# A change to a kernel

A Trainium2 kernel in raw Bass. Each change is traced through the code before it is run; then its result is given, and at the end why.

## The inputs

The reference program's inputs, by name, type and shape:

~~~text
x: float32 [8, 256, 256]
ctx_2048: float32 [8, 64, 256]
mask_BxS2_bk0: bool [8, 64]
L0_ffn_up_kernel: float32 [256, 1024]
L0_ffn_up_bias: float32 [1024]
L0_ffn_down_kernel: float32 [1024, 256]
L0_ffn_down_bias: float32 [256]
L1_xattn_wq: float32 [256, 2048]
L1_xattn_wk: float32 [256, 512]
L1_xattn_wv: float32 [256, 512]
L1_xattn_wo: float32 [2048, 256]
L1_xattn_wk_ctx: float32 [256, 512]
L1_xattn_wv_ctx: float32 [256, 512]
L1_xattn_q_norm_w: float32 [128]
L1_xattn_k_norm_w: float32 [128]
L1_ffn_w_fc: float32 [1024, 256]
L1_ffn_w_proj: float32 [256, 1024]
~~~

## The kernel

This version passes the check below. Parts that the changes do not touch are left out, as marked.

~~~python
from contextlib import ExitStack
import concourse.bass as bass
from concourse import mybir
P = 128
F32 = mybir.dt.float32
BF16 = mybir.dt.bfloat16
FP16 = mybir.dt.float16
U8 = mybir.dt.uint8
U32 = mybir.dt.uint32
ALU = mybir.AluOpType
ACT = mybir.ActivationFunctionType
AX = mybir.AxisListType.X
NB, S, D = 8, 256, 256
T = 64
DH = D // P
TT = S // P
# ... lines 17 to 19 left out
REP = NH // NG
NP = NH // 2
LN_EPS, RMS_EPS = 1e-5, 1e-6
# ... lines 23 to 29 left out
def part(eng, sem, value):
    if not isinstance(value, int) or value > 0:
        eng.wait_ge(sem, value)
class Link:
    def __init__(self, eng, sem, base=0):
        self.eng, self.sem, self.base, self.n = eng, sem, base, 0
    def __call__(self, ins):
        self.n += 1
        ins.then_inc(self.sem, 1)
        self.eng.wait_ge(self.sem, self.base + self.n)
class Search:
    CH = 512
# ... lines 42 to 44 left out
    def __init__(self, nc, sb, sem, name, first):
        self.nc, self.sb, self.first = nc, sb, first
        self.loaded, self.ticked, self.neared, self.scaled, self.off, self.squared, self.summed, self.chosen = (
            sem(f"{name}_{x}") for x in ("shrink_loaded", "ticked", "neared", "scaled", "off", "squared",
# ... lines 49 to 58 left out
    def tick(self, act, b, u):
        n = self.UNITS * b + u
        act.wait_ge(self.loaded, b + 1)
        part(act, self.summed, n - 1)
        self.nc.scalar.activation(self.slot(u), self.mag(u), ACT.Identity, bias=self.sb["magic"][:, 0:1],
                                  scale=self.sb["cur"][:, 1]).then_inc(self.ticked, 1)
# ... lines 65 to 68 left out
    def distance(self, pool, b, u):
        n = self.UNITS * b + u
        pool.wait_ge(self.neared, n + 1)
        pool.sem_inc(self.gate, 1)
# ... lines 73 to 75 left out
        self.nc.gpsimd.tensor_tensor(self.slot(u), self.slot(u), self.mag(u), ALU.subtract).then_inc(self.off, 1)
    def square(self, act, b, u):
        act.wait_ge(self.off, self.UNITS * b + u + 1)
        self.nc.scalar.activation(self.slot(u), self.slot(u), ACT.Square).then_inc(self.squared, 1)
    def total(self, dve, b, u, link):
        n = self.UNITS * b + u
        nc, sb = self.nc, self.sb
# ... lines 83 to 86 left out
        if u == self.UNITS - 1:
# ... lines 88 to 92 left out
            nc.vector.scalar_tensor_tensor(sb["best"][:], sb["upd"][:], sb["cur"][:, 0], sb["best"][:],
                                           ALU.mult, ALU.add).then_inc(self.chosen, 1)
            dve.wait_ge(self.chosen, b + 1)
def block_a(nc, dr, sb, ex):
    with ExitStack() as ctx:
        def local(name, shape, dt):
            return ctx.enter_context(nc.sbuf_tensor(f"a_{name}", shape, dt))
        def sem(name):
            return ctx.enter_context(nc.semaphore(name))
# ... lines 102 to 115 left out
        CH = 512
# ... lines 117 to 143 left out
        shifted, dve_link, pool_link = sem("shifted"), sem("a_dve_link"), sem("a_pool_link")
# ... lines 145 to 148 left out
        def _(sp):
# ... lines 150 to 161 left out
            sp.dma_start(sb["X"][:], dr["x"].rearrange("b (t p) d -> p (b t) d", p=P)).then_inc(ld_x, 16)
# ... lines 163 to 172 left out
        def _(act):
# ... lines 174 to 178 left out
            nc.scalar.copy(wc_hi[:], stage_c.rearrange("p h g i d -> p h (g i d)")).then_inc(hi_done, 1)
# ... lines 180 to 188 left out
            act.dma_start(sb["norms"][:, 0], dr["q_norm"].partition_broadcast(P)).then_inc(ld_tab, 16)
            act.dma_start(sb["norms"][:, 1], dr["k_norm"].partition_broadcast(P)).then_inc(ld_tab, 16)
# ... lines 191 to 194 left out
            for h in range(DH):
                act.wait_ge(rows_t, h + 1)
                nc.scalar.copy(sb["ctxT_hi"][:, h], p_ctx[h][:]).then_inc(ctx_hi_done, 1)
            act.wait_ge(ld_ctx, 16)
            nc.scalar.copy(sb["ctx_hi"][:], ctx_keys).then_inc(hi_done, 1)
# ... lines 200 to 208 left out
            for u, (r, gp) in enumerate(units):
# ... lines 210 to 214 left out
                nc.scalar.copy(vf_hi[:, r, 2 * gp:2 * gp + 2, :], p_kv[u % 2][:, :, 1, :]).then_inc(kv_act, 1)
# ... lines 216 to 219 left out
            nc.scalar.copy(sb["wq_hi"][:], stage_q).then_inc(hi_done, 1)
            act.wait_ge(ld_kv, 64)
            nc.scalar.copy(sb["wkv_hi"][:], stage_kv.rearrange("p h g i d -> p h (g i d)")).then_inc(hi_done, 1)
# ... lines 223 to 227 left out
            nc.scalar.copy(sb["wo_hi"][:], stage_q.rearrange("p h (k n) -> p (h k) n", n=D)).then_inc(hi_done, 1)
            act.wait_ge(ld_tab, 16 * 7)
        @block.gpsimd
        def _(pool):
            link = Link(pool, pool_link)
            nc.gpsimd.memset(sb["magic"][:], MAGIC)
            nc.gpsimd.memset(sb["neghalf"][:], -0.5).then_inc(half_set, 1)
            pool.wait_ge(half_set, 1)
            pool.wait_ge(hi_done, 1)
            nc.gpsimd.tensor_tensor(wc_lo[:], stage_c.rearrange("p h g i d -> p h (g i d)"), wc_hi[:],
                                    ALU.subtract).then_inc(lo_done, 1)
# ... lines 239 to 242 left out
                link(nc.gpsimd.tensor_tensor(krms[:, u % 2], kvar[:, u % 2], sb["neghalf"][:, 0:2], ALU.pow))
# ... lines 244 to 257 left out
            nc.gpsimd.tensor_tensor(sb["wq_lo"][:], stage_q, sb["wq_hi"][:], ALU.subtract).then_inc(lo_done, 1)
            pool.wait_ge(hi_done, 4)
            nc.gpsimd.tensor_tensor(sb["wkv_lo"][:], stage_kv.rearrange("p h g i d -> p h (g i d)"),
                                    sb["wkv_hi"][:], ALU.subtract).then_inc(lo_done, 1)
            pool.wait_ge(hi_done, 5)
            nc.gpsimd.tensor_tensor(sb["wo_lo"][:], stage_q.rearrange("p h (k n) -> p (h k) n", n=D),
                                    sb["wo_hi"][:], ALU.subtract).then_inc(lo_done, 1)
# ... lines 265 to 276 left out
        def _(dve):
            link = Link(dve, dve_link)
            def fp4(c):
# ... lines 280 to 290 left out
                link(nc.vector.tensor_scalar(top[:], scale[:], 6.0, None, ALU.mult))
# ... lines 292 to 295 left out
                link(nc.vector.tensor_scalar(trunc[:], trunc[:], 1.0625, None, ALU.mult))
                link(nc.vector.scalar_tensor_tensor(rnd[:], expo[:], HALF_STEP, trunc[:], ALU.mult, ALU.add))
                link(nc.vector.scalar_tensor_tensor(quant[:], expo[:], -HALF_STEP, rnd[:], ALU.mult, ALU.add))
# ... lines 299 to 304 left out
            def kt_copy(u):
                r, gp = units[u]
                dve.wait_ge(kt_hi, u + 1)
                at = slice(2 * gp, 2 * gp + 2), slice(r * P, (r + 1) * P)
                nc.vector.tensor_tensor(sb["kcT_lo"][:, at[0], at[1]], p_kt[u % 2][:],
                                        sb["kcT_hi"][:, at[0], at[1]], ALU.subtract).then_inc(kt_lo, 1)
            fp4(0)
            fp4(1)
            for h in range(DH):
                dve.wait_ge(ctx_hi_done, h + 1)
                nc.vector.tensor_tensor(sb["ctxT_lo"][:, h], p_ctx[h][:], sb["ctxT_hi"][:, h], ALU.subtract
                                        ).then_inc(ctx_lo_done, 1)
            dve.wait_ge(ld_small, 16)
            for u, (r, gp) in enumerate(units):
# ... lines 319 to 323 left out
                nc.vector.tensor_tensor(kraw[:, u % 2], p_kv[u % 2][:, :, 0, :],
                                        knorm[:].unsqueeze(1).to_broadcast([P, 2, HD]), ALU.mult)
                nc.vector.tensor_tensor(vf_lo[:, r, 2 * gp:2 * gp + 2, :], p_kv[u % 2][:, :, 1, :],
                                        vf_hi[:, r, 2 * gp:2 * gp + 2, :], ALU.subtract).then_inc(kv_dve, 1)
# ... lines 328 to 333 left out
            for i in range(2):
                nrm = sb["norms"][:, i].rearrange("p (a d) -> p a d", a=1).to_broadcast([P, TT, HD])
                nc.vector.tensor_tensor(sb["cosw"][:, i], sb["rope"][:, 0], nrm, ALU.mult)
                swapped = sb["norms"][:, i].rearrange("p (a h d) -> p a h d", a=1, h=2)[:, :, ::-1, :]
                for t in range(TT):
                    nc.vector.tensor_tensor(sb["sinw"][:, i, t].rearrange("p (h d) -> p h d", h=2),
                                            sb["rope"][:, 1, t].rearrange("p (h d) -> p h d", h=2),
                                            swapped[:, 0], ALU.mult)
        @block.tensor
        def _(pe):
            pe.wait_ge(ld_rows, 32)
            for h in range(DH):
                for r in range(NB // 2):
# ... lines 347 to 359 left out
            for u, (r, gp) in enumerate(units):
# ... lines 361 to 375 left out
def block_b(nc, dr, sb):
    with ExitStack() as ctx:
        def local(name, shape, dt):
            return ctx.enter_context(nc.sbuf_tensor(f"b_{name}", shape, dt))
        def sem(name):
            return ctx.enter_context(nc.semaphore(name))
        def bank(name, shape):
            return ctx.enter_context(nc.psum_tensor(f"b_{name}", shape, F32))
        X = sb["X"]
        stats = local("stats", [P, 3, TT, 6], F32)
        mv = local("mv", [P, 3, TT, 2], F32)
        var = local("var", [P, 3, TT], F32)
        rstd = local("rstd", [P, 3, TT], F32)
        xn = local("xn", [P, 3, TT, D], F32)
        aT_hi = local("aT_hi", [P, DH, S], FP16)
        aT_lo = local("aT_lo", [P, DH, S], FP16)
        zT_hi = local("zT_hi", [P, DH, S], FP16)
        zT_lo = local("zT_lo", [P, DH, S], FP16)
        sc = local("sc", [P, TT, T], F32)
        scm = local("scm", [P, TT, T], F32)
        smax = local("smax", [P, TT], F32)
        nbias = local("nbias", [P, TT], F32)
        expd = local("expd", [P, TT, T], F32)
# ... lines 399 to 401 left out
        prob = local("prob", [P, TT, T], F32)
        pT_hi = local("pT_hi", [T, S], BF16)
        pT_lo = local("pT_lo", [T, S], BF16)
        gel = local("gel", [P, 2, 2, S], F32)
        gT_hi = local("gT_hi", [P, FK, S], BF16)
        gT_lo = local("gT_lo", [P, FK, S], BF16)
        xb = local("xb", [P, TT, D], F32)
        p_t = [bank(f"p_t{i}", [P, DH, S]) for i in range(2)]
        p_h = [bank(f"p_h{i}", [P, 2, S]) for i in range(2)]
# ... lines 411 to 418 stand in the diff
        scored, max_done, bias_done, exp_done, prob_done = (sem(x) for x in (
            "scored", "max_done", "bias_done", "exp_done", "prob_done"))
        probs_turned, probs_hi, probs_lo, read_out, attn_added = (sem(x) for x in (
            "probs_turned", "probs_hi", "probs_lo", "read_out", "attn_added"))
# ... lines 423 to 446 stand in the diff
                         dr["w_fc"].rearrange("(k p) n -> p k n", p=P)).then_inc(ld_w, 16)
            sp.dma_start(sb["W"][:, 1, :].rearrange("p (h n) -> p h n", h=DH),
                         dr["w_proj"].rearrange("(h p) n -> p h n", p=P)).then_inc(ld_w, 16)
            sp.wait_ge(ld_w, 32)
        @block.tensor
        def _(pe):
            def turn(n, k, slot):
                for t in range(TT):
                    for h in range(DH):
                        last = nc.tensor.transpose(p_t[slot][:, h, t * P:(t + 1) * P],
# ... lines 457 to 463 stand in the diff
                    n = 0
                    for h in range(DH):
                        w = sb["w4"][:, 0, h * F + k * P:h * F + (k + 1) * P]
                        for z in (zT_hi, zT_lo):
                            last = nc.tensor.matmul(p_h[j % 2][:, i, :], w, z[:, h, :], start=n == 0,
# ... lines 469 to 483 left out
            def score(a):
                pe.wait_ge(turn_lo[0], a + 1)
                part(pe, max_done, a)
                for t in range(TT):
                    n = 0
                    for h in range(DH):
                        q = [z[:, h, t * P:(t + 1) * P] for z in (aT_hi, aT_lo)]
                        c = [sb[k][:, h, bass.ds(a * T, T)] for k in ("ctxT_hi", "ctxT_lo")]
                        for i, j in ((0, 0), (0, 1), (1, 0)):
                            last = nc.tensor.matmul(p_s[:, t, :], q[i], c[j], start=n == 0,
                                                    stop=n == 3 * DH - 1)
                            n += 1
# ... lines 496 to 507 stand in the diff
                    p = [z[:, t * P:(t + 1) * P] for z in (pT_hi, pT_lo)]
                    v = [sb[k][:, bass.ds(a, 1), :].rearrange("k b d -> k (b d)") for k in ("ctx_hi", "ctx_lo")]
# ... lines 510 to 542 stand in the diff
            def turn(n, k, slot, hi):
                act.wait_ge(turned[n], k + 1)
                nc.scalar.copy(hi, p_t[slot][:]).then_inc(turn_hi[n], 1)
            def gelu(b, j):
                act.wait_ge(up_out, 4 * b + j + 1)
                part(act, gelu_lo, 4 * b + j - 1)
# ... lines 549 to 553 left out
            def gelu_part(b, j):
                act.wait_ge(gelu_done, 4 * b + j + 1)
                part(act, down_out, 4 * (b - 1) + j + 1)
                nc.scalar.copy(gT_hi[:, 2 * j:2 * j + 2, :], gel[:, j % 2]).then_inc(gelu_hi, 1)
            def exps(a):
                act.wait_ge(bias_done, a + 1)
                for t in range(TT):
# ... lines 561 to 622 stand in the diff
            over_batches(pool, body)
        @block.vector
        def _(dve):
            def magnitudes():
                link = Link(dve, mag_link)
                blocks = sb["mag"][:].rearrange("p (a b) -> p a b", b=QBLK)
# ... lines 629 to 631 left out
                                             0x7FFFFFFF, None, ALU.bitwise_and))
                link(nc.vector.tensor_reduce(sb["err"][:], blocks, AX, ALU.max))
                link(nc.vector.tensor_scalar(sb["base"][:], sb["err"][:], 1e-8, 1.0 / QMAX, ALU.max, ALU.mult))
                link(nc.vector.reciprocal(sb["upd"][:], sb["base"][:]))
                nc.vector.memset(sb["best_err"][:], 3e38)
                link(nc.vector.memset(sb["best"][:], 1.0))
# ... lines 638 to 645 stand in the diff
                                              X[:, bass.ds(b * TT + t, 1), :].rearrange("p a d -> p (a d)"))
                link(last)
# ... lines 648 to 662 stand in the diff
            def gelu_rest(b, j):
# ... lines 664 to 708 stand in the diff
                        gelu_rest(b - 1, 3)
                    if j >= 2 and j % 2 == 0 and ffn:
                        gelu_rest(b, j // 2 - 1)
                    if j == 2 and tail:
                        dve.wait_ge(down_out, 4 * b)
                        dve.wait_ge(bias_added, b)
                        nc.vector.tensor_tensor(X[:, bass.ds((b - 1) * TT, TT), :], p_y[:], xb[:], ALU.add
# ... lines 716 to 739 stand in the diff
                    magnitudes()
            over_batches(dve, body)
def block_c(nc, sb):
    with ExitStack() as ctx:
        def local(name, shape, dt):
            return ctx.enter_context(nc.sbuf_tensor(f"c_{name}", shape, dt))
        def sem(name):
            return ctx.enter_context(nc.semaphore(name))
        def bank(name, shape):
            return ctx.enter_context(nc.psum_tensor(f"c_{name}", shape, F32))
        X = sb["X"]
        ROW = [T + P * (t + 1) for t in range(TT)]
# ... lines 752 to 771 left out
        pT_hi = local("pT_hi", [P, 2, 3, 2 * S], BF16)
        pT_lo = local("pT_lo", [P, 2, 3, 2 * S], BF16)
# ... lines 774 to 778 left out
        p_t = [bank(f"p_t{i}", [P, 2 * S]) for i in range(2)]
# ... lines 780 to 787 left out
        max_done, search_link, pool_link = sem("c_max_done"), sem("c_search_link"), sem("c_pool_link")
        pe_gate, pool_gate = sem("c_pe_gate"), sem("c_pool_gate")
        find = Search(nc, sb, sem, "c", NB)
        block = ctx.enter_context(nc.Block())
        LAG = 3
        def over_batches(eng, body):
            body(-1, False, True)
            body(0, True, True)
            with eng.Fori(1, NB - 1) as b:
                body(b, True, True)
            body(NB - 1, True, False)
        def made(b, j, attn, nxt):
            if j < 0:
                return (1, b) if attn else None
            if j < 4:
                return (2 + j // 2, b) if attn else None
            return ((j - 4) // 2, b + 1) if nxt and j < NP else None
        def steps(b, attn, nxt):
            for j in range(NP if nxt else NP + LAG):
                def pair(lag):
                    k = j - lag
                    if not attn or k >= NP or (k < 0 and isinstance(b, int) and b == 0):
                        return None
                    return (b, k) if k >= 0 else (b - 1, k + NP)
                ahead = (b, j + 1) if attn and j < NP - 1 else (b + 1, 0) if nxt and j == NP - 1 else None
                yield j, made(b, j, attn, nxt), made(b, j - 1, attn, nxt), pair, ahead
        @block.tensor
        def _(pe):
            def project(g, B, t, kv):
# ... lines 817 to 819 left out
                rows = [sb[k][:, bass.ds(B, 1)].rearrange("p b h s -> p (b h) s") for k in ("xT_hi", "xT_lo")]
# ... lines 821 to 830 left out
            def turn(g, B, t, kv):
                n = 2 * (2 * (NG * B + g) + t) + kv
                pe.wait_ge(rot_done, n + 1)
                part(pe, x_lo, n)
                for r in ([REP] if kv else range(REP)):
                    last = nc.tensor.transpose(p_x[:, r % REP, :], rot[:, t, r, :], sb["ident"][:])
                last.then_inc(x_out, 1)
            def score(b, j, i):
# ... lines 839 to 842 left out
                for t in range(TT):
                    out = p_s[i][:, OFF[t]:OFF[t] + ROW[t]]
                    q = [z[:, h, t * P:(t + 1) * P] for z in (qT_hi, qT_lo)]
                    k = [z[:, g, 0:ROW[t] - T] for z in (kT_hi, kT_lo)]
                    kc = [sb[z][:, g, bass.ds(b * T, T)] for z in ("kcT_hi", "kcT_lo")]
                    for n, (x, y) in enumerate(((0, 0), (0, 1), (1, 0))):
                        nc.tensor.matmul(out[:, 0:T], q[x], kc[y], start=n == 0, stop=n == 2,
                                         skip_group_check=True)
                        last = nc.tensor.matmul(out[:, T:ROW[t]], q[x], k[y], start=False, stop=n == 2,
# ... lines 852 to 856 left out
            def turn_probs(b, j, u):
                n = 3 * (NP * b + j) + u
                pe.wait_ge(prob_done, 2 * (NP * b + j) + 2)
                part(pe, t_lo, n - 1)
                if u == 0:
                    pe.sem_inc(pe_gate, 1)
                out = p_t[(j + u) % 2]
                for i in range(2):
                    for t in range(TT):
                        if u == 2 and t == 0:
                            continue
                        lo, wide = (0, T) if u == 0 else (T + (u - 1) * P, P)
                        col = i * P if u == 2 else i * S + t * P
                        last = nc.tensor.transpose(out[0:wide, col:col + P],
                                                   prob[:, j % 2, i, OFF[t] + lo:OFF[t] + lo + wide],
                                                   sb["ident"][:])
                last.then_inc(t_out, 1)
            def values(b, j):
# ... lines 875 to 880 left out
                for u, (rows, wide, v) in enumerate(((P, 2 * S, own[0]), (T, 2 * S, con), (P, S, own[1]))):
                    at = (1, 0, 2)[u]
# ... lines 883 to 889 left out
            def finish(b, j):
# ... lines 891 to 893 left out
                for i in range(2):
                    h = 2 * j + i
                    for t in range(TT):
                        at = slice(i * S + t * P, i * S + (t + 1) * P)
# ... lines 898 to 931 left out
        def _(act):
            def squares(g, B, t, kv):
# ... lines 934 to 936 left out
                for r in range(1 if kv else REP):
                    at = REP if kv else r
# ... lines 939 to 943 left out
            def turn(g, B, t, kv):
                act.wait_ge(x_out, 2 * (2 * (NG * B + g) + t) + kv + 1)
                part(act, scored, 2 * (NP * (B - 1) + 2 * g + 2))
                if kv:
                    ins = nc.scalar.copy(kT_hi[:, g, t * P:(t + 1) * P], p_x[:, 0, :])
                else:
                    ins = nc.scalar.copy(qT_hi[:, REP * g:REP * (g + 1), t * P:(t + 1) * P], p_x[:])
                ins.then_inc(x_hi, 1)
            def exps(b, j, i):
                n = NP * b + j
                act.wait_ge(bias_done, 2 * n + i + 1)
                part(act, t_out, 3 * (n - 1))
                for t in range(TT):
                    last = nc.scalar.activation(prob[:, j % 2, i, OFF[t]:OFF[t] + ROW[t]],
                                                p_s[i][:, OFF[t]:OFF[t] + ROW[t]], ACT.Exp,
                                                bias=nbias[:, j % 2, i, t:t + 1],
                                                scale=qrms[:, 2 * j + i, t:t + 1],
                                                accum_out=rsum[:, j % 2, i, t:t + 1])
                last.then_inc(exp_done, 1)
            def turn_probs(b, j, u):
                act.wait_ge(t_out, 3 * (NP * b + j) + u + 1)
                part(act, o_out, NP * b + j - 1)
                rows, wide = (T if u == 0 else P), (S if u == 2 else 2 * S)
                nc.scalar.copy(pT_hi[0:rows, j % 2, u, 0:wide], p_t[(j + u) % 2][0:rows, 0:wide]).then_inc(t_hi, 1)
            def values(b, j):
                act.wait_ge(o_out, NP * b + j + 1)
                part(act, wo_done, NP * b + j - 1)
                nc.scalar.copy(oT_hi[:, j % 2], p_o[:].rearrange("p i s -> p (i s)")).then_inc(o_hi, 1)
# ... lines 972 to 1002 left out
        def _(pool):
            def rotate(g, B, t, kv):
# ... lines 1005 to 1013 left out
                pool.sem_inc(pool_gate, 1)
                link(nc.gpsimd.tensor_scalar(mean[:], ssq[:], 1.0 / HD, RMS_EPS, ALU.mult, ALU.add))
                link(nc.gpsimd.tensor_tensor(rms[:], mean[:], sb["neghalf"][:, 0:REP + 1], ALU.pow))
                pool.sem_inc(pool_gate, 1)
                nc.gpsimd.tensor_scalar(qrms[:, REP * g:REP * (g + 1), t], rms[:, 0:REP], HD ** -0.5, 1.0,
                                        ALU.mult, ALU.mult).then_inc(q_scaled, 1)
                link(nc.gpsimd.tensor_tensor(rot[:, t, REP], rc[:, REP], rs[:, REP], ALU.add))
                pool.sem_inc(pool_gate, 1)
                nc.gpsimd.tensor_scalar(rot[:, t, REP], rot[:, t, REP], rms[:, REP:REP + 1], 1.0,
                                        ALU.mult, ALU.mult).then_inc(rot_done, 1)
            def normalise(b, j, i):
                pool.wait_ge(inv_done, 2 * (NP * b + j) + i + 1)
                pool.sem_inc(pool_gate, 1)
# ... lines 1027 to 1030 left out
            def body(b, attn, nxt):
                if attn:
                    find.load(pool, b)
                for j, now, before, pair, ahead in steps(b, attn, nxt):
                    t = j % 2
                    if pair(0):
                        normalise(*pair(0), 0)
                        normalise(*pair(0), 1)
                    if now:
                        rotate(*now, t, 0)
                    if pair(0):
                        find.distance(pool, b, j)
                    if now:
                        rotate(*now, t, 1)
            over_batches(pool, body)
        @block.vector
        def _(dve):
            def rope(g, B, t, kv):
# ... lines 1049 to 1051 left out
                heads, at = (1, slice(REP, REP + 1)) if kv else (REP, slice(0, REP))
# ... lines 1053 to 1061 left out
            def turn(g, B, t, kv):
                dve.wait_ge(x_hi, 2 * (2 * (NG * B + g) + t) + kv + 1)
                at = slice(t * P, (t + 1) * P)
                if kv:
                    ins = nc.vector.tensor_tensor(kT_lo[:, g, at], p_x[:, 0, :], kT_hi[:, g, at], ALU.subtract)
                else:
                    heads = slice(REP * g, REP * (g + 1))
                    ins = nc.vector.tensor_tensor(qT_lo[:, heads, at], p_x[:], qT_hi[:, heads, at], ALU.subtract)
                ins.then_inc(x_lo, 1)
            def maxima(b, j, i):
# ... lines 1072 to 1075 left out
                last.then_inc(max_done, 1)
            def biases(b, j, i):
                n = 2 * (NP * b + j) + i
                dve.wait_ge(max_done, n + 1)
                dve.wait_ge(q_scaled, 2 * (NG * b + 2 * j // REP) + 2)
                nc.vector.scalar_tensor_tensor(nbias[:, j % 2, i], smax[:, i], -1.0, qrms[:, 2 * j + i],
                                               ALU.mult, ALU.mult).then_inc(bias_done, 1)
# ... lines 1083 to 1086 left out
            def turn_probs(b, j, u):
                dve.wait_ge(t_hi, 3 * (NP * b + j) + u + 1)
                rows, wide = (T if u == 0 else P), (S if u == 2 else 2 * S)
                nc.vector.tensor_tensor(pT_lo[0:rows, j % 2, u, 0:wide], p_t[(j + u) % 2][0:rows, 0:wide],
                                        pT_hi[0:rows, j % 2, u, 0:wide], ALU.subtract).then_inc(t_lo, 1)
            def add(b):
                dve.wait_ge(wo_done, NP * (b + 1))
                here = X[:, bass.ds(b * TT, TT), :]
                nc.vector.tensor_tensor(here, p_y[:], here, ALU.add).then_inc(y_added, 1)
            def values(b, j):
                dve.wait_ge(o_hi, NP * b + j + 1)
                nc.vector.tensor_tensor(oT_lo[:, j % 2], p_o[:].rearrange("p i s -> p (i s)"), oT_hi[:, j % 2],
                                        ALU.subtract).then_inc(o_lo, 1)
# ... lines 1100 to 1138 left out
def block_d(nc, sb, out):
    with ExitStack() as ctx:
        def local(name, shape, dt):
            return ctx.enter_context(nc.sbuf_tensor(f"d_{name}", shape, dt))
        def sem(name):
            return ctx.enter_context(nc.semaphore(name))
        def bank(name, shape):
            return ctx.enter_context(nc.psum_tensor(f"d_{name}", shape, F32))
        X = sb["X"]
        GT = 4
        NGR = NB * TT // GT
        GS = GT * P
        CH, CB = 512, 512 // QBLK
# ... lines 1152 to 1160 left out
        tick = local("tick", [P, 2, CH], F32)
# ... lines 1162 to 1166 left out
        mv = local("mv", [P, GT, 2], F32)
        var = local("var", [P, GT], F32)
        rstd = local("rstd", [P, GT], F32)
        xn = local("xn", [P, GT, D], F32)
        zT_hi = local("zT_hi", [P, 2, DH, GS], FP16)
        zT_lo = local("zT_lo", [P, 2, DH, GS], FP16)
# ... lines 1173 to 1176 left out
        p_t = [bank(f"p_t{h}", [P, GS]) for h in range(DH)]
# ... lines 1178 to 1180 left out
        norm_stat, norm_rstd, norm_done, turned, z_hi, z_lo = (sem(x) for x in (
# ... lines 1182 to 1184 left out
        dve_link, pool_link = sem("d_dve_link"), sem("d_pool_link")
# ... lines 1186 to 1202 left out
        def _(pe):
# ... lines 1204 to 1228 left out
            def turn(i):
                pe.wait_ge(norm_done, i + 1)
                part(pe, z_lo, DH * i)
                for h in range(DH):
                    for t in range(GT):
                        last = nc.tensor.transpose(p_t[h][:, t * P:(t + 1) * P], xn[:, t, h * P:(h + 1) * P],
                                                   sb["ident"][:])
                    last.then_inc(turned, 1)
# ... lines 1237 to 1255 left out
        def _(act):
            def weights(c):
                act.wait_ge(w_out, c + 1)
                dst, (a, b) = weight_place(c, fc_hi, pj_hi)
                nc.scalar.copy(dst, p_h[c % 2][:].rearrange("p (a b) -> p a b", a=a)).then_inc(w_hi, 1)
            def turn(i, slot):
                for h in range(DH):
                    act.wait_ge(turned, DH * i + h + 1)
                    part(act, up_out, FK * (i - 1))
                    nc.scalar.copy(zT_hi[:, slot, h, :], p_t[h][:]).then_inc(z_hi, 1)
            def body(i, slot, ffn, nxt):
# ... lines 1267 to 1271 left out
                for k in range(FK):
                    if ffn:
# ... lines 1274 to 1279 left out
                        nc.scalar.copy(gT_hi[:, k % 2], sq[:, k % 2]).then_inc(g_hi, 1)
# ... lines 1281 to 1284 left out
        def _(pool):
            link = Link(pool, pool_link)
            def body(i, slot, ffn, nxt):
                if nxt:
                    pool.wait_ge(norm_stat, i + 2)
                    link(nc.gpsimd.tensor_scalar(var[:], mv[:, :, 1], 1.0, LN_EPS, ALU.mult, ALU.add))
                    nc.gpsimd.tensor_tensor(rstd[:], var[:], sb["neghalf"][:, 0:GT], ALU.pow).then_inc(norm_rstd, 1)
                if i < 0:
                    for c in range(NCH):
                        w = Wf[:, c * CH:(c + 1) * CH]
                        pool.wait_ge(deq_done, c + 1)
                        link(nc.gpsimd.tensor_tensor(moved[:, c % 2], deq[:, c % 2], w, ALU.subtract))
                        part(pool, w_out, c - 1)
                        nc.gpsimd.tensor_tensor(wq[:, c % 2], w, moved[:, c % 2], ALU.add).then_inc(wq_done, 1)
            over_groups(body)
        @block.vector
        def _(dve):
            link = Link(dve, dve_link)
            def dequantise(c):
# ... lines 1304 to 1312 left out
                nc.vector.tensor_tensor(of(deq), of(near), wide(step), ALU.mult).then_inc(deq_done, 1)
            def weights(c):
                dve.wait_ge(w_hi, c + 1)
                lo, (a, b) = weight_place(c, fc_lo, pj_lo)
                hi, _ = weight_place(c, fc_hi, pj_hi)
                nc.vector.tensor_tensor(lo, p_h[c % 2][:].rearrange("p (a b) -> p a b", a=a), hi, ALU.subtract
                                        ).then_inc(w_lo, 1)
            def stat(i):
                for t in range(GT):
                    last = nc.vector.bn_stats(stats[:, t, :], X[:, GT * i + t, :])
                link(last)
                for t in range(GT):
                    last = nc.vector.bn_aggr(mv[:, t, :], stats[:, t, :])
                last.then_inc(norm_stat, 1)
            def normed(i):
                dve.wait_ge(norm_rstd, i + 1)
                part(dve, turned, DH * i)
                for t in range(GT):
                    last = nc.vector.tensor_scalar(xn[:, t, :], X[:, GT * i + t, :], mv[:, t, 0:1], rstd[:, t:t + 1],
                                                   ALU.subtract, ALU.mult)
                last.then_inc(norm_done, 1)
            def turn(i, slot):
                for h in range(DH):
                    dve.wait_ge(z_hi, DH * i + h + 1)
                    nc.vector.tensor_tensor(zT_lo[:, slot, h, :], p_t[h][:], zT_hi[:, slot, h, :], ALU.subtract
                                            ).then_inc(z_lo, 1)
            def square(i, k):
                n = FK * i + k
                dve.wait_ge(rect_done, n + 1)
                part(dve, g_lo, n - 1)
                nc.vector.tensor_tensor(sq[:, k % 2], rect[:, k % 2], rect[:, k % 2], ALU.mult).then_inc(sq_done, 1)
# ... lines 1344 to 1348 left out
            def add(i):
                dve.wait_ge(down_out, FK * (i + 1))
                for s in range(2):
                    here = X[:, GT * i + 2 * s:GT * i + 2 * s + 2, :]
# ... lines 1353 to 1382 left out
        def _(sp):
# ... lines 1384 to 1389 left out
            sp.wait_ge(stored, 16 * NB)
def program(nc, out, **dr):
    with ExitStack() as ctx:
        sb = {}
# ... lines 1394 to 1467 left out
~~~

## The check

Each version is built for the chip and then run in the instruction-level simulator with its race detector on. The run must end, and the outputs must be finite and agree with the reference within bounds. A version can fail by a data race, a semaphore race, a deadlock, NaN or inf, wrong values, a read of memory that it has not written, or a refusal by the build. The simulator fills memory that was never written with NaN and refuses most reads of bytes that still belong to an earlier tile.

## Change 1, to the kernel above

~~~diff
--- before.py
+++ after.py
@@ -411,8 +411,7 @@
         p_s = bank("p_s", [P, TT, T])
         p_r = bank("p_r", [P, TT, D])
         p_y = bank("p_y", [P, TT, D])
-        outer_stat, outer_rstd, outer_done = sem("outer_stat"), sem("outer_rstd"), sem("outer_done")
-        ffn_stat, ffn_rstd, ffn_normed = sem("ffn_stat"), sem("ffn_rstd"), sem("ffn_normed")
+        norm_stat, norm_rstd, norm_done = sem("norm_stat"), sem("norm_rstd"), sem("norm_done")
         turned = [sem(f"turned{n}") for n in range(3)]
         turn_hi = [sem(f"turn_hi{n}") for n in range(3)]
         turn_lo = [sem(f"turn_lo{n}") for n in range(3)]
@@ -423,24 +422,22 @@
         up_out, gelu_done, gelu_hi, gelu_lo, down_out, ffn_added, bias_added = (sem(x) for x in (
             "up_out", "gelu_done", "gelu_hi", "gelu_lo", "down_out", "ffn_added", "bias_added"))
         ld_w, mag_set = sem("ld_w"), sem("mag_set")
-        attn_link, outer_link, search_link, mag_link = (sem(x) for x in (
-            "attn_link", "outer_link", "b_search_link", "mag_link"))
-        pool_outer_link, pool_ffn_link = sem("pool_outer_link"), sem("pool_ffn_link")
+        attn_link, norm_link, search_link, mag_link, pool_link = (sem(x) for x in (
+            "attn_link", "norm_link", "b_search_link", "mag_link", "b_pool_link"))
         pe_gate, dve_gate, pool_gate = sem("b_pe_gate"), sem("b_dve_gate"), sem("b_pool_gate")
         find = Search(nc, sb, sem, "b", 0)
         block = ctx.enter_context(nc.Block())
         STEPS = 8
-        def has(b, head=True, attn=True, ffn=True, tail=True):
-            return b, head, attn, ffn, tail
+        STAGES = (("head", 3), ("soft", 2), ("read", 1), ("ffn", 0), ("tail", -1))
         def over_batches(eng, body):
-            body(*has(-2, attn=False, ffn=False, tail=False))
-            body(*has(-1, ffn=False, tail=False))
-            body(*has(0, tail=False))
-            with eng.Fori(1, NB - 2) as b:
-                body(*has(b))
-            body(*has(NB - 2, head=False))
-            body(*has(NB - 1, head=False, attn=False))
-            body(*has(NB, head=False, attn=False, ffn=False))
+            def whole(b):
+                body(b, *[0 <= b + ahead < NB for _, ahead in STAGES])
+            for b in range(-3, 1):
+                whole(b)
+            with eng.Fori(1, NB - 3) as b:
+                body(b, *[True] * len(STAGES))
+            for b in range(NB - 3, NB + 1):
+                whole(b)
         @block.sync
         def _(sp):
             sp.dma_start(sb["W"][:, 0, :].rearrange("p (k n) -> p k n", k=FK),
@@ -457,7 +454,7 @@
                                                    xn[:, n, t, h * P:(h + 1) * P], sb["ident"][:])
                 last.then_inc(turned[n], 1)
             def up(b, j):
-                pe.wait_ge(turn_lo[2], b + 1)
+                pe.wait_ge(turn_lo[1], b + 1)
                 part(pe, gelu_done, 4 * b + j - 1)
                 for i in range(2):
                     k = 2 * j + i
@@ -496,12 +493,12 @@
                 last.then_inc(scored, 1)
             def turn_probs(a):
                 pe.wait_ge(prob_done, a + 1)
-                part(pe, turn_lo[2], a)
+                part(pe, turn_lo[1], a)
                 pe.sem_inc(pe_gate, 1)
                 for t in range(TT):
                     last = nc.tensor.transpose(p_t[1][0:T, 0, t * P:(t + 1) * P], prob[:, t, :], sb["ident"][:])
                 last.then_inc(probs_turned, 1)
-            def read(a):
+            def readout(a):
                 pe.wait_ge(probs_lo, a + 1)
                 part(pe, attn_added, a)
                 for t in range(TT):
@@ -510,33 +507,32 @@
                     for n, (i, j) in enumerate(((0, 0), (0, 1), (1, 0))):
                         last = nc.tensor.matmul(p_r[:, t, :], p[i], v[j], start=n == 0, stop=n == 2)
                 last.then_inc(read_out, 1)
-            def body(b, head, attn, ffn, tail):
+            def body(b, head, soft, read, ffn, tail):
                 for j in range(STEPS):
-                    if j == 0 and attn:
-                        score(b + 1)
+                    if j == 0 and read:
+                        turn_probs(b + 1)
+                    if j == 0 and soft:
+                        score(b + 2)
                     if j == 1 and tail:
                         down(b - 1, 3)
                     if j % 2 and ffn:
                         up(b, j // 2)
-                    if j == 3 and attn:
-                        turn_probs(b + 1)
                     if j >= 3 and j % 2 and ffn:
                         down(b, j // 2 - 1)
-                    if j == 4 and attn:
-                        read(b + 1)
-                    if j == 5 and head:
-                        pe.wait_ge(outer_done, b + 3)
+                    if j == 2 and read:
+                        readout(b + 1)
+                    if j == 6:
+                        pe.wait_ge(norm_done, b + 4)
+                    if j == 6 and head:
                         if tail:
-                            part(pe, turn_lo[1], b - 1)
-                        turn(0, b + 2, 0)
-                    if j == 6 and tail:
-                        pe.wait_ge(outer_done, b + 3)
-                        pe.wait_ge(turn_lo[0], b + 3 if head else NB)
-                        turn(1, b - 1, 0)
-                    if j == 7 and attn:
-                        pe.wait_ge(ffn_normed, b + 2)
+                            part(pe, turn_lo[2], b - 1)
+                        turn(0, b + 3, 0)
+                    if j == 6 and read:
                         pe.wait_ge(probs_lo, b + 2)
-                        turn(2, b + 1, 1)
+                        turn(1, b + 1, 1)
+                    if j == 7 and tail:
+                        pe.wait_ge(turn_lo[0], b + 4 if head else NB)
+                        turn(2, b - 1, 0)
             over_batches(pe, body)
         @block.scalar
         def _(act):
@@ -561,62 +557,57 @@
                     last = nc.scalar.activation(expd[:, t, :], scm[:, t, :], ACT.Exp, bias=nbias[:, t:t + 1],
                                                 scale=D ** -0.5, accum_out=rsum[:, t:t + 1])
                 last.then_inc(exp_done, 1)
-            def body(b, head, attn, ffn, tail):
+            def body(b, head, soft, read, ffn, tail):
                 for j in range(STEPS):
-                    if j == 1 and attn:
-                        exps(b + 1)
+                    if j == 0 and read:
+                        act.wait_ge(probs_turned, b + 2)
+                        nc.scalar.copy(pT_hi[:], p_t[1][0:T, 0, :]).then_inc(probs_hi, 1)
+                    if j == 1 and soft:
+                        exps(b + 2)
+                    if ffn:
+                        find.tick(act, b, j)
                     if j % 2 and ffn:
                         gelu(b, j // 2)
-                    if ffn:
-                        find.tick(act, b, j)
-                        if j >= 1:
-                            find.square(act, b, j - 1)
+                    if ffn and j >= 1:
+                        find.square(act, b, j - 1)
                     if j % 2 and ffn:
                         gelu_part(b, j // 2)
-                    if j == 4 and attn:
-                        act.wait_ge(probs_turned, b + 2)
-                        nc.scalar.copy(pT_hi[:], p_t[1][0:T, 0, :]).then_inc(probs_hi, 1)
-                    if j == 5 and head:
-                        turn(0, b + 2, 0, aT_hi[:])
-                    if j == 6 and tail:
-                        turn(1, b - 1, 0, sb["xT_hi"][:, bass.ds(b - 1, 1)].rearrange("p b h s -> p (b h) s"))
-                    if j == 7 and attn:
-                        turn(2, b + 1, 1, zT_hi[:])
+                    if j == 6 and head:
+                        turn(0, b + 3, 0, aT_hi[:])
+                    if j == 7 and read:
+                        turn(1, b + 1, 1, zT_hi[:])
+                    if j == 7 and tail:
+                        turn(2, b - 1, 0, sb["xT_hi"][:, bass.ds(b - 1, 1)].rearrange("p b h s -> p (b h) s"))
                 if ffn:
                     find.square(act, b, STEPS - 1)
             over_batches(act, body)
         @block.gpsimd
         def _(pool):
-            def rsqrt(n, m, link, done):
-                pool.sem_inc(pool_gate, 1)
-                here = slice(n, n + m)
-                link(nc.gpsimd.tensor_scalar(var[:, here], mv[:, here, :, 1], 1.0, LN_EPS, ALU.mult, ALU.add))
-                half = sb["neghalf"][:, 0:m * TT].rearrange("p (m t) -> p m t", t=TT)
-                nc.gpsimd.tensor_tensor(rstd[:, here], var[:, here], half, ALU.pow).then_inc(done, 1)
-            def body(b, head, attn, ffn, tail):
+            def body(b, head, soft, read, ffn, tail):
                 if ffn:
                     if isinstance(b, int) and b == 0:
                         pool.wait_ge(mag_set, 1)
                     find.load(pool, b)
+                norms = [n for n, there in enumerate((head, read, tail)) if there]
                 for j in range(STEPS):
-                    if j == 1 and attn:
-                        pool.wait_ge(max_done, b + 2)
+                    if j == 0 and soft:
+                        pool.wait_ge(max_done, b + 3)
                         pool.sem_inc(pool_gate, 1)
                         nc.gpsimd.tensor_scalar(nbias[:], smax[:], -D ** -0.5, 1.0, ALU.mult, ALU.mult
                                                 ).then_inc(bias_done, 1)
                     if j == 4:
-                        pool.wait_ge(outer_stat, b + 3)
-                        n, m = (0, 2) if head and tail else (0, 1) if head else (1, 1)
-                        if head or tail:
-                            rsqrt(n, m, Link(pool, pool_outer_link, b + 2), outer_rstd)
-                    if j == 6 and attn:
-                        pool.wait_ge(ffn_stat, b + 2)
-                        rsqrt(2, 1, Link(pool, pool_ffn_link, b + 1), ffn_rstd)
+                        link = Link(pool, pool_link, b + 3)
+                        pool.wait_ge(norm_stat, b + 4)
+                        pool.sem_inc(pool_gate, 1)
+                        at = slice(norms[0], norms[-1] + 1)
+                        half = sb["neghalf"][:, 0:len(norms) * TT].rearrange("p (m t) -> p m t", t=TT)
+                        link(nc.gpsimd.tensor_scalar(var[:, at], mv[:, at, :, 1], 1.0, LN_EPS, ALU.mult, ALU.add))
+                        nc.gpsimd.tensor_tensor(rstd[:, at], var[:, at], half, ALU.pow).then_inc(norm_rstd, 1)
                     if ffn:
                         find.distance(pool, b, j)
-                    if j == 3 and ffn:
+                    if j == 5 and ffn:
                         part(pool, ffn_added, b)
-                        pool.wait_ge(ffn_normed, b + 1)
+                        pool.wait_ge(attn_added, b + 1)
                         nc.gpsimd.tensor_tensor(xb[:], X[:, bass.ds(b * TT, TT), :],
                                                 sb["down_b"][:].unsqueeze(1).to_broadcast([P, TT, D]), ALU.add
                                                 ).then_inc(bias_added, 1)
@@ -638,8 +629,8 @@
                 nc.vector.tensor_tensor(blocks, blocks, sb["upd"][:].unsqueeze(2).to_broadcast([P, NBLK, QBLK]),
                                         ALU.mult).then_inc(mag_set, 1)
                 dve.wait_ge(mag_set, 1)
-            def stat(batches, link, done):
-                at = [(n, t, b) for n, b in batches.items() for t in range(TT)]
+            def stat(norms, link):
+                at = [(n, t, b) for n, b in norms.items() for t in range(TT)]
                 dve.sem_inc(dve_gate, 1)
                 for n, t, b in at:
                     last = nc.vector.bn_stats(stats[:, n, t, :],
@@ -648,15 +639,15 @@
                 dve.sem_inc(dve_gate, 1)
                 for n, t, b in at:
                     last = nc.vector.bn_aggr(mv[:, n, t, :], stats[:, n, t, :])
-                last.then_inc(done, 1)
-            def normed(batches, done):
-                for n, b in batches.items():
+                last.then_inc(norm_stat, 1)
+            def normed(norms):
+                for n, b in norms.items():
                     for t in range(TT):
                         last = nc.vector.tensor_scalar(xn[:, n, t, :],
                                                        X[:, bass.ds(b * TT + t, 1), :].rearrange("p a d -> p (a d)"),
                                                        mv[:, n, t, 0:1], rstd[:, n, t:t + 1],
                                                        ALU.subtract, ALU.mult)
-                last.then_inc(done, 1)
+                last.then_inc(norm_done, 1)
             def turn(n, k, slot, lo, hi):
                 dve.wait_ge(turn_hi[n], k + 1)
                 nc.vector.tensor_tensor(lo, p_t[slot][:], hi, ALU.subtract).then_inc(turn_lo[n], 1)
@@ -664,45 +655,32 @@
                 dve.wait_ge(gelu_hi, 4 * b + j + 1)
                 nc.vector.tensor_tensor(gT_lo[:, 2 * j:2 * j + 2, :], gel[:, j % 2], gT_hi[:, 2 * j:2 * j + 2, :],
                                         ALU.subtract).then_inc(gelu_lo, 1)
-            def body(b, head, attn, ffn, tail):
-                a = b + 1
+            def body(b, head, soft, read, ffn, tail):
                 wide = [P, TT, T]
-                link = Link(dve, attn_link, 4 * a + a)
+                link = Link(dve, attn_link, 4 * (b + 2))
                 choose = Link(dve, search_link, find.LINKS * b)
-                outer = {}
-                if head:
-                    outer[0] = b + 2
-                if tail:
-                    outer[1] = b - 1
+                norms = {n: b + ahead for n, (there, ahead) in enumerate(((head, 3), (read, 1), (tail, -1))) if there}
                 for j in range(STEPS):
-                    if j == 0 and attn:
+                    if j == 0 and soft:
+                        a = b + 2
                         dve.wait_ge(scored, a + 1)
                         link(nc.vector.tensor_tensor(sc[:], p_s[:],
                                                      sb["keep"][:, bass.ds(a, 1), :].to_broadcast(wide), ALU.mult))
                         link(nc.vector.tensor_tensor(scm[:], sc[:],
                                                      sb["drop"][:, bass.ds(a, 1), :].to_broadcast(wide), ALU.add))
                         nc.vector.tensor_reduce(smax[:], scm[:], AX, ALU.max).then_inc(max_done, 1)
-                    if j == 2 and attn:
+                    if j == 0 and read:
+                        dve.wait_ge(probs_hi, b + 2)
+                        nc.vector.tensor_tensor(pT_lo[:], p_t[1][0:T, 0, :], pT_hi[:], ALU.subtract
+                                                ).then_inc(probs_lo, 1)
+                    if j == 2 and soft:
+                        a = b + 2
                         dve.wait_ge(exp_done, a + 1)
                         link(nc.vector.reciprocal(rinv[:], rsum[:]))
                         link(nc.vector.tensor_tensor(rval[:], rinv[:],
                                                      sb["valid"][:, bass.ds(a, 1)].to_broadcast([P, TT]), ALU.mult))
                         nc.vector.tensor_tensor(prob[:], expd[:], rval[:].unsqueeze(2).to_broadcast(wide), ALU.mult
                                                 ).then_inc(prob_done, 1)
-                    if j == 4 and attn:
-                        dve.wait_ge(probs_hi, a + 1)
-                        nc.vector.tensor_tensor(pT_lo[:], p_t[1][0:T, 0, :], pT_hi[:], ALU.subtract
-                                                ).then_inc(probs_lo, 1)
-                    if j == 4 and outer:
-                        dve.wait_ge(outer_rstd, b + 3)
-                        part(dve, turned[0], (b + 2) if head else NB)
-                        if tail:
-                            part(dve, turned[1], b - 1)
-                        normed(outer, outer_done)
-                    if j == 6 and attn:
-                        dve.wait_ge(ffn_rstd, a + 1)
-                        part(dve, turned[2], a)
-                        normed({2: a}, ffn_normed)
                     if ffn:
                         find.near(dve, b, j)
                     if j == 0 and tail:
@@ -716,24 +694,30 @@
                                                 ).then_inc(ffn_added, 1)
                     if ffn and j >= 1:
                         find.total(dve, b, j - 1, choose)
-                    if j == 3 and outer:
+                    if j == 3 and read:
+                        dve.wait_ge(read_out, b + 2)
+                        here = X[:, bass.ds((b + 1) * TT, TT), :]
+                        nc.vector.tensor_tensor(here, p_r[:], here, ALU.add).then_inc(attn_added, 1)
+                    if j == 3:
+                        if read:
+                            dve.wait_ge(attn_added, b + 2)
                         if tail:
                             dve.wait_ge(ffn_added, b)
-                        stat(outer, Link(dve, outer_link, b + 2), outer_stat)
-                    if j == 5 and attn:
-                        dve.wait_ge(read_out, a + 1)
-                        here = X[:, bass.ds(a * TT, TT), :]
-                        nc.vector.tensor_tensor(here, p_r[:], here, ALU.add).then_inc(attn_added, 1)
-                        dve.wait_ge(attn_added, a + 1)
-                        stat({2: a}, link, ffn_stat)
-                    if j == 6 and head:
-                        turn(0, b + 2, 0, aT_lo[:], aT_hi[:])
-                    if j == 7 and tail:
-                        xt = [sb[k][:, bass.ds(b - 1, 1)].rearrange("p b h s -> p (b h) s")
-                              for k in ("xT_lo", "xT_hi")]
-                        turn(1, b - 1, 0, *xt)
-                    if j == 7 and attn:
-                        turn(2, b + 1, 1, zT_lo[:], zT_hi[:])
+                        stat(norms, Link(dve, norm_link, b + 3))
+                    if j == 5:
+                        dve.wait_ge(norm_rstd, b + 4)
+                        part(dve, turned[0], b + 3 if head else NB)
+                        part(dve, turned[1], b + 1 if read else NB)
+                        if tail:
+                            part(dve, turned[2], b - 1)
+                        normed(norms)
+                    if j == 7 and head:
+                        turn(0, b + 3, 0, aT_lo[:], aT_hi[:])
+                    if j == 7 and read:
+                        turn(1, b + 1, 1, zT_lo[:], zT_hi[:])
+                if tail:
+                    xt = [sb[k][:, bass.ds(b - 1, 1)].rearrange("p b h s -> p (b h) s") for k in ("xT_lo", "xT_hi")]
+                    turn(2, b - 1, 0, *xt)
                 if ffn:
                     find.total(dve, b, STEPS - 1, choose)
                 if isinstance(b, int) and b == -1:
~~~

### Trace

1. The diff, hunk by hunk.
- Semaphores: `outer_*` and `ffn_*` become `norm_stat`, `norm_rstd`, `norm_done`. The links become `norm_link` and `pool_link`.
- `over_batches`: five stages (head +3, soft +2, read +1, ffn 0, tail -1). Bodies run for b = -3..0, then a loop over 1..4, then 5..8 with NB = 8.
- PE: `up` and `turn_probs` wait on `turn_lo[1]`. `read` is renamed `readout`. The three turns move to j = 6, 6 and 7 and touch `xn`, `p_t[0]` and `p_t[1]`.
- ACT: the `pT_hi` copy moves to j = 0, `exps(b + 2)` stays at j = 1, tick now precedes gelu, and the head and tail turns move.
- Pool: one rsqrt per body over `mv`, `var`, `rstd` and `neghalf[:, 0:len(norms) * TT]`. The `xb` write moves to j = 5 behind `attn_added`.
- DVE: one `stat` at j = 3 and one `normed` at j = 5 with waits on `turned[0..2]`. The attention add moves to j = 3, and the turns go to j = 7 and the body's end.

2. Stage flags come from `0 <= b + ahead < NB`.
- b = -3: head only (batch 0).
- b = -2: head 1, soft 0.
- b = -1: head 2, soft 1, read 0.
- b = 0: head 3, soft 2, read 1, ffn 0.
- b = 1..4: all five.
- b = 5: soft 7, read 6, ffn 5, tail 4.
- b = 6: read 7, ffn 6, tail 5.
- b = 7: ffn 7, tail 6.
- b = 8: tail 7.
Each batch passes each stage once. The normalised slots are [0], [0], [0,1], [0,1], [0,1,2], then [1,2], [1,2], [2], [2]. They are always non-empty and contiguous, so `slice(norms[0], norms[-1] + 1)` matches the length.

3. Do the link bases still agree? `norm_link` gets one increment per body, with base `b + 3` running 0..11. `pool_link` follows the same arithmetic. `attn_link` lost the link inside the ffn stat, so 5 per batch become 4 (two at j = 0, two at j = 2), and the base `4 * (b + 2)` is 0 at b = -2. The base of -4 at b = -3 is never waited on. All counts agree.

4. `norm_stat`, `norm_rstd` and `norm_done` rise once per body. The waits at `b + 4` ask for 1 in body -3 and 12 in body 8. In body -3, DVE at j = 3 skips both conditional waits, runs `stat({0: 0}, ...)` and raises `norm_stat` to 1. Pool waits for 1, links once, and raises `norm_rstd` to 1. Both are met.

5. DVE in body -3 at j = 5 has three unconditional lines ahead of `normed(norms)`. `dve.wait_ge(norm_rstd, b + 4)` asks for 1 and passes. `part(dve, turned[0], b + 3 if head else NB)` has head true and value 0, so `part` emits nothing. `part(dve, turned[1], b + 1 if read else NB)` has read false, since b + 1 = -2. The conditional expression covers the whole argument, so the value is NB = 8.

6. Could `part` suppress that wait? It reads `if not isinstance(value, int) or value > 0: eng.wait_ge(sem, value)`. The value 8 is a positive int, so the wait for `turned[1] >= 8` is emitted. It stands ahead of `normed(norms)`, with no `if read` around it. The `else NB` arm suits b = 7 and 8, where read has ended, but it is also taken at b = -3 and -2, where read has not begun.

7. Who raises `turned[1]`? Only PE's `turn(1, b + 1, 1)`, under `if j == 6 and read`, via `last.then_inc(turned[n], 1)`. The first such call is in body -1 and the eighth in body 6. PE must first pass body -3, where `if j == 6: pe.wait_ge(norm_done, b + 4)` asks for `norm_done >= 1`. The only increment of `norm_done` is the last line of DVE's `normed`, behind the wait for 8. DVE waits on PE's `turned[1]`, and PE waits on DVE's `norm_done`. The cycle is closed.

8. Could another engine break it? ACT in body -3 waits in `turn(0, 0, 0, ...)` for `turned[0] >= 1`, which PE raises only after its `norm_done` wait. Pool reaches body -2 and waits for `max_done >= 1`, a DVE increment. Every compute engine is stuck in body -3 or at the start of body -2. No runtime value matters, because the flags are Python booleans.

9. Does anything fail sooner at run time? Body -3 touches X batch 0, `stats`, `mv`, `var` and `rstd`, slot 0 only. Stats to aggregation is ordered by `link(last)`, `mv` to Pool by `norm_stat`, and `var` to the power by the Pool link. No race shows there.

10. Is a build refusal possible? `neghalf` is now sliced to 3 * TT = 6 columns. It was 4 in this block, and block C uses REP + 1. The group arithmetic `2 + j // 2` and `(j - 4) // 2` suggests NG = 4, NP = 8, NH = 16, hence 5 columns. The declaration is left out, so whether 6 fit cannot be settled here. Nothing printed shows it to be too narrow.

11. Remaining places, briefly.
- `prob` is overwritten for b + 2 at j = 2 after `exp_done`. That follows `scored`, which PE issues after `turn_probs(b + 1)`. The Trainium skill's TensorE page states that matmuls complete in program order, so this is ordered.
- `p_t[1]` alternates through `turn_lo[1]` and `probs_lo`.
- `p_t[0]` alternates through `turn_lo[2] >= b - 1` before turn 0 and `turn_lo[0] >= b + 4` before turn 2.
- `xb` reads X batch b after `attn_added >= b + 1`, and the tail add waits for `bias_added`.
The steady state holds together.

12. Weighing: the wait for `turned[1] >= 8` in body -3 is certain on every schedule and comes first in block B. The unseen width of `neghalf` is the only rival, and no printed line supports it. The forecast is a deadlock at the start of block B, with DVE waiting on `turned[1]` and PE on `norm_done`.

Verdict before the run: it deadlocks (chance of passing: 2 in 100).

### Result

The version deadlocked.

~~~text
DeadlockException: Deadlock detected!
simulate(): machine quiescent with 61 timeline(s) still parked — deadlock:
  core 0 I-1346: parked on SemWait { wait: SyncWait { sync_type: semaphore, id: 133, ant_name: Some("turned0"), wait_mode: sem_ge_imm, wait_value: Some(1), wait_reg: None }, receive_overhead_ns: 8 }
  core 0 I-1805: parked on SemWait { wait: SyncWait { sync_type: semaphore, id: 143, ant_name: Some("max_done"), wait_mode: sem_ge_imm, wait_value: Some(1), wait_reg: None }, receive_overhead_ns: 8 }
  core 0 I-2137: parked on SemWait { wait: SyncWait { sync_type: semaphore, id: 134, ant_name: Some("turned1"), wait_mode: sem_ge_imm, wait_value: Some(8), wait_reg: None }, receive_overhead_ns: 7 }
[cut]
~~~

## Trying a fix

Steps 5 to 7 found this: with b = -3, the `else NB` arm makes DVE wait for `turned1` at 8. The `turned0` >= 1 line is ACT's and `max_done` >= 1 is Pool's, as step 8 says. The wait is needed only once slot 1 is in use; the other printed `else NB` arms are sound.

~~~diff
--- before.py
+++ after.py
@@ -708,5 +708,6 @@
                         dve.wait_ge(norm_rstd, b + 4)
                         part(dve, turned[0], b + 3 if head else NB)
-                        part(dve, turned[1], b + 1 if read else NB)
+                        if read or tail:
+                            part(dve, turned[1], b + 1 if read else NB)
                         if tail:
                             part(dve, turned[2], b - 1)
~~~

Bodies -3 and -2 have neither read nor tail, so DVE reaches `normed` and PE gets `norm_done`. Body -1 asks for 0, and body b up to 6 for b + 1, raised by PE one body earlier. Bodies 7 and 8 ask for 8, raised in body 6. The remaining risk is a hidden fault in the later bodies or left-out lines. The build accepted the six-column slice of `neghalf`, and the remaining cross-engine waits trace through. Chance of passing: 88 in 100.

The patched version passed the check.

The pass confirms that the wait ahead of the first use of slot 1 was the fault; the patched version was not run on a chip. The patch cures it and gives up none of the change. The try calls the wait needed once slot 1 is in use, but by the printed code it adds no order there either. In bodies 0 to 6, DVE's `turn(1, b + 1, 1, ...)` of the body before has already waited for `turn_hi[1]` at the same count, which ACT raises only after its own wait for `turned[1]` at that count. In bodies 7 and 8 the same turn in body 6 has already covered the count of 8. No other printed arm needs mending.

## Why change 1 failed

A final count in an `else` arm can be met only if all its increments can come before the wait passes. Here they can where the flag is false because the stage has ended, and cannot where the stage has not begun. For `head`, the first stage, having ended is the only way to be false.

`read` starts two bodies after `head`, so its arm is also taken before the stage begins. Before the change, the wait on this turn, then numbered 2, was `part(dve, turned[2], a)` inside `if j == 6 and attn`, so no early body met it.

By the code a chip would hang too, since no timing meets the wait; the Trainium skill's page on debugging hangs names unsatisfiable semaphore waits as a usual cause. Not run on a chip.

The trace in hindsight. The forecast was right, and steps 5 to 7 decided it. Step 10 rested on left-out lines: it inferred NG, NP and NH and left the width of `neghalf` open. The build had already accepted the slice of up to 6 columns, since the failing version reached the simulator, and the patched version keeps it. Its pass also supports step 11's reading of the steady state under the simulator.

To carry over. When a wait in a software pipeline takes a final count in the `else` arm of a stage flag, evaluate that arm in the prologue too, where the flag is false because the stage has not begun, and check that the increments can come before the wait.
